# A change to a kernel

A Trainium2 kernel in Tile. Each change is traced through the code before it is run; then its result is given, and at the end why.

## The inputs

The reference program's inputs, by name, type and shape:

~~~text
x: float32 [4, 256, 256]
ctx_1024: float32 [4, 4096, 256]
L0_xattn_Wq1: float32 [256, 512]
L0_xattn_Wk1: float32 [256, 512]
L0_xattn_Wv1: float32 [256, 512]
L0_xattn_Wk2: float32 [256, 512]
L0_xattn_Wv2: float32 [256, 512]
L0_xattn_Wo: float32 [512, 256]
L0_xattn_bo: float32 [256]
L0_attn_ln_w: float32 [256]
L0_attn_ln_b: float32 [256]
L0_attn_r_w1: float32 [256, 128]
L0_attn_r_b1: float32 [128]
L0_attn_r_w2: float32 [128, 1]
L0_attn_r_b2: float32 [1]
L0_attn_Wq: float32 [256, 256]
L0_attn_bq: float32 [256]
L0_attn_Wk: float32 [256, 256]
L0_attn_bk: float32 [256]
L0_attn_Wv: float32 [256, 256]
L0_attn_bv: float32 [256]
L0_attn_Wo: float32 [256, 256]
L0_attn_bo: float32 [256]
L0_attn_in_w: float32 [256, 1024]
L0_attn_conv_w: float32 [512, 4]
L0_attn_conv_b: float32 [512]
L0_attn_xproj_w: float32 [512, 48]
L0_attn_dt_w: float32 [16, 512]
L0_attn_dt_b: float32 [512]
L0_attn_A_log: float32 [512, 16]
L0_attn_Dp: float32 [512]
L0_attn_out_w: float32 [512, 256]
L0_ffn_router_w: float32 [8, 256]
L0_ffn_w_gate: float32 [8, 512, 256]
L0_ffn_w_up: float32 [8, 512, 256]
L0_ffn_w_down: float32 [8, 256, 512]
~~~

## The kernel

This version passes the check below. Parts that the changes do not touch are left out, as marked.

~~~python
from contextlib import ExitStack
import concourse.bass as bass
import concourse.tile as tile
from concourse import mybir
from concourse.masks import make_identity
from concourse._compat import with_exitstack
F32 = mybir.dt.float32
AF = mybir.ActivationFunctionType
ALU = mybir.AluOpType
AX = mybir.AxisListType
PSUM = bass.MemoryType.PSUM
P = 128
B, T, D = 4, 256, 256
S = 4096
NT = B * T // P
KD = D // P
H, HD = 8, 64
INNER = H * HD
NKEY = S + T
NKT = NKEY // P
GK = 1024
NG = (NKEY + GK - 1) // GK
AH, AHD = 16, 16
KTOP = T // 4
NBOT = T - KTOP
DIN, DS, DC, DTR = 512, 16, 4, 16
NDT = DIN // P
NSS = B * NBOT
E, HID = 8, 512
NHC = HID // P
EPS = 1e-5
def bc(ap, axis, n):
    ap = ap.unsqueeze(axis)
    shape = list(ap.shape)
    shape[axis] = n
    return ap.to_broadcast(shape)
@with_exitstack
def perceiver_layer(ctx: ExitStack, tc: tile.TileContext, a: dict, out: bass.AP):
    nc = tc.nc
    const = ctx.enter_context(tc.tile_pool(name="const", bufs=1))
    resid = ctx.enter_context(tc.tile_pool(name="resid", bufs=1))
    small = ctx.enter_context(tc.tile_pool(name="small", bufs=2))
    x_sb = resid.tile([P, NT, D], F32, name="x_sb")
    nc.sync.dma_start(out=x_sb, in_=a["x"].rearrange("b (h p) d -> p (b h) d", p=P))
    ident = const.tile([P, P], F32, name="ident")
    make_identity(nc, ident)
    ones = const.tile([P, P], F32, name="ones")
    nc.gpsimd.memset(ones, 1.0)
    eps_t = const.tile([P, 1], F32, name="eps_t")
    nc.gpsimd.memset(eps_t, EPS)
    def row_bc(name):
        t = const.tile([P, D], F32, name=f"{name}_bc")
        nc.scalar.dma_start(out=t, in_=a[name].partition_broadcast(P))
        return t
    def col(pool, name, n):
        t = pool.tile([P, n], F32, name=f"{name}_col")
        nc.scalar.dma_start(out=t, in_=a[name].rearrange("(c p) -> p c", p=P))
        return t
    def rows(pool, name, n, m, q=None):
        t = pool.tile([P, n, m], F32, name=f"{name}_sb")
        (q or nc.scalar).dma_start(out=t, in_=a[name].rearrange("(c p) m -> p c m", p=P))
        return t
# ... lines 63 to 69 left out
    r_b2 = const.tile([P, 1], F32, name="r_b2_bc")
    nc.scalar.dma_start(out=r_b2, in_=a["r_b2"].partition_broadcast(P))
    def layernorm(dst, src):
        mv = small.tile([P, NT, 2], F32, name="mv")
        for t in range(NT):
            st = small.tile([P, 6], F32, name="st")
            nc.vector.bn_stats(out=st, in_=src[:, t, :])
            nc.vector.bn_aggr(out=mv[:, t, :], in_=st)
        rs = small.tile([P, NT], F32, name="rs")
        nc.scalar.activation(rs, mv[:, :, 1], AF.Sqrt, bias=eps_t)
        nc.vector.reciprocal(rs, rs)
        for t in range(NT):
            nc.vector.tensor_scalar(
                out=dst[:, t, :], in0=src[:, t, :], scalar1=mv[:, t, 0:1],
                scalar2=rs[:, t : t + 1], op0=ALU.subtract, op1=ALU.mult,
            )
    def transpose_tokens(psp, tag, dst, src):
        for c in range(KD):
            for t0 in range(0, NT, 4):
                pt = psp.tile([P, 512], F32, tag=tag, name="ptok")
                for j in range(4):
                    nc.tensor.transpose(
                        pt[:, j * P : (j + 1) * P], src[:, t0 + j, c * P : (c + 1) * P], ident
                    )
                nc.scalar.copy(dst[:, c, t0 * P : (t0 + 4) * P], pt)
    with ExitStack() as s1:
        wp = s1.enter_context(tc.tile_pool(name="xw", bufs=1))
        big = s1.enter_context(tc.tile_pool(name="xbig", bufs=1))
        ktp = s1.enter_context(tc.tile_pool(name="xkt", bufs=2))
        wk = s1.enter_context(tc.tile_pool(name="xwk", bufs=2))
        ps_s = s1.enter_context(tc.tile_pool(name="ps_s", bufs=2, space=PSUM))
        ps_t = s1.enter_context(tc.tile_pool(name="ps_t", bufs=2, space=PSUM))
        ps_o = s1.enter_context(tc.tile_pool(name="ps_o", bufs=1, space=PSUM))
        wq1 = rows(wp, "wq1", KD, INNER)
        wk2 = rows(wp, "wk2", KD, INNER)
        wv2 = rows(wp, "wv2", KD, INNER)
        wk1 = rows(wp, "wk1", KD, INNER)
        wv1 = rows(wp, "wv1", KD, INNER)
        wo = rows(wp, "xwo", NHC, D)
        bo_bc = row_bc("xbo")
        def load_ctx(b):
            t = big.tile([P, KD, S], F32, tag="ctxT", name="ctxT")
            for h in range(2):
                for c in range(KD):
                    cols = slice(h * (S // 2), (h + 1) * (S // 2))
                    nc.sync.dma_start(
                        out=t[:, c, cols], in_=a["ctxT"][b, c * P : (c + 1) * P, cols]
                    )
            return t
        ctxT = load_ctx(0)
        x1T = big.tile([P, KD, NT * P], F32, name="x1T")
        x1 = wk.tile([P, NT, D], F32, tag="oall", name="x1", bufs=1)
        layernorm(x1, x_sb)
        transpose_tokens(ps_t, "pt", x1T, x1)
        nc.gpsimd.tensor_tensor(x_sb, x_sb, bc(bo_bc, 1, NT), ALU.add)
        for b in range(B):
            if b:
                ctxT = load_ctx(b)
            tok = slice(b * T, (b + 1) * T)
            qT = wk.tile([P, H // 2, T], F32, name="qT")
            ps = ps_s.tile([P, GK], F32, tag="s", name="psq")
            for i in range(H // 2):
                for c in range(KD):
                    nc.tensor.matmul(
                        ps[:, i * T : (i + 1) * T], wq1[:, c, i * P : (i + 1) * P],
                        x1T[:, c, tok], start=(c == 0), stop=(c == KD - 1),
                    )
            nc.vector.tensor_scalar_mul(qT.rearrange("p i t -> p (i t)"), ps, HD ** -0.5)
            ao = wk.tile([P, 2, INNER], F32, name="ao")
            for half in range(2):
                hc = slice(half * 256, half * 256 + 256)
                vt = big.tile([P, NKT, 256], F32, tag="vt", name="vt")
                for k0 in range(0, NKT, 4):
                    n = min(4, NKT - k0)
                    ps = ps_s.tile([P, GK], F32, tag="s", name="psv")
                    for k in range(k0, k0 + n):
                        for c in range(KD):
                            if k < S // P:
                                lhsT, rhs = ctxT[:, c, k * P : (k + 1) * P], wv2[:, c, hc]
                            else:
                                t = 2 * b + k - S // P
                                lhsT, rhs = x1T[:, c, t * P : (t + 1) * P], wv1[:, c, hc]
                            nc.tensor.matmul(
                                ps[:, (k - k0) * 256 : (k - k0 + 1) * 256], lhsT, rhs,
                                start=(c == 0), stop=(c == KD - 1),
                            )
                    nc.vector.tensor_copy(
                        vt[:, k0 : k0 + n, :].rearrange("p k d -> p (k d)"), ps[:, : n * 256]
                    )
                nm = wk.tile([P, 2, 4, NG], F32, name="nm")
                ls = wk.tile([P, 2, 4, NG], F32, name="ls")
                oall = wk.tile([P, 2, 4, NG * HD], F32, tag="oall", name="oall", bufs=1)
                def project_keys(hp):
                    kt = ktp.tile([P, NKEY], F32, tag="kt", name="kt")
                    for g in range(NG):
                        w = min(GK, NKEY - g * GK)
                        ps = ps_s.tile([P, GK], F32, tag="s", name="psk")
                        for j in range(0, w, 512):
                            m = min(512, w - j)
                            for c in range(KD):
                                if g * GK < S:
                                    wt, rhs = wk2, ctxT[:, c, g * GK + j : g * GK + j + m]
                                else:
                                    wt, rhs = wk1, x1T[:, c, tok]
                                nc.tensor.matmul(
                                    ps[:, j : j + m], wt[:, c, hp * P : (hp + 1) * P], rhs,
                                    start=(c == 0), stop=(c == KD - 1),
                                )
                        nc.scalar.copy(kt[:, g * GK : g * GK + w], ps[:, :w])
                    return kt
                def scores(hp, qt, g, kt):
                    w = min(GK, NKEY - g * GK)
                    pss = [ps_s.tile([P, GK], F32, tag="s", name=f"pss{j}") for j in range(2)]
                    for c0 in range(0, w, 512):
                        m = min(512, w - c0)
                        for j in range(2):
                            r = slice(j * HD, (j + 1) * HD)
                            nc.tensor.matmul(
                                pss[j][:, c0 : c0 + m], qT[r, hp, qt * P : (qt + 1) * P],
                                kt[r, g * GK + c0 : g * GK + c0 + m], start=True, stop=True,
                            )
                    pr = []
                    for j in range(2):
                        h = (hp % 2) * 2 + j
                        nc.vector.tensor_reduce(
                            out=nm[:, qt, h, g : g + 1], in_=pss[j][:, :w], axis=AX.X,
                            op=ALU.max, negate=True,
                        )
                        p = wk.tile([P, GK], F32, tag=f"p{j}", name=f"p{j}")
                        nc.scalar.activation(
                            p[:, :w], pss[j][:, :w], AF.Exp, bias=nm[:, qt, h, g : g + 1],
                            accum_out=ls[:, qt, h, g : g + 1],
                        )
                        pr.append(p)
                    return pr
                evac = [0]
                def values(hp, qt, g, pr, po):
                    w = min(GK, NKEY - g * GK)
                    blocks = [(j, c0) for j in range(2) for c0 in range(0, w, 512)]
                    def turn(j, c0):
                        n = min(512, w - c0) // P
                        pt = ps_t.tile([P, 512], F32, tag="pt", name="pt")
                        for i in range(n):
                            nc.tensor.transpose(
                                pt[:, i * P : (i + 1) * P],
                                pr[j][:, c0 + i * P : c0 + (i + 1) * P], ident,
                            )
                        st = wk.tile([P, 512], F32, tag="pts", name="pts", bufs=4)
                        evac[0] += 1
                        if evac[0] % 2:
                            nc.vector.tensor_copy(st[:, : n * P], pt[:, : n * P])
                        else:
                            nc.scalar.copy(st[:, : n * P], pt[:, : n * P])
                        return st
                    def multiply(j, c0, st):
                        h = (hp % 2) * 2 + j
                        n = min(512, w - c0) // P
                        for i in range(n):
                            k = (g * GK + c0) // P + i
                            nc.tensor.matmul(
                                po[j][:, g * HD : (g + 1) * HD], st[:, i * P : (i + 1) * P],
                                vt[:, k, h * HD : (h + 1) * HD],
                                start=(c0 == 0 and i == 0), stop=(c0 + (i + 1) * P == w),
                            )
                    held = None
                    for j, c0 in blocks:
                        st = turn(j, c0)
                        if held is not None:
                            multiply(*held)
                        held = (j, c0, st)
                    multiply(*held)
                    if g == NG - 1:
                        for j in range(2):
                            h = (hp % 2) * 2 + j
                            nc.vector.tensor_copy(oall[:, qt, h, :], po[j])
                held = None
                for hp in (2 * half, 2 * half + 1):
                    kt = project_keys(hp)
                    for qt in range(2):
                        po = None
                        for g in range(NG):
                            pr = scores(hp, qt, g, kt)
                            if held is not None:
                                values(*held)
                            if po is None:
                                po = [
                                    ps_o.tile([P, NG * HD], F32, tag=f"o{j}", name=f"po{j}")
                                    for j in range(2)
                                ]
                            held = (hp, qt, g, pr, po)
                values(*held)
                nmf = nm.rearrange("p q h g -> p (q h) g")
                lsf = ls.rearrange("p q h g -> p (q h) g")
                mm = small.tile([P, 8], F32, name="mm")
                nc.vector.tensor_reduce(out=mm, in_=nmf, axis=AX.X, op=ALU.min)
                wg = small.tile([P, 8, NG], F32, name="wg")
                nc.vector.tensor_tensor(wg, bc(mm, 2, NG), nmf, ALU.subtract)
                nc.scalar.activation(wg, wg, AF.Exp)
                lw = small.tile([P, 8, NG], F32, name="lw")
                nc.vector.tensor_tensor(lw, wg, lsf, ALU.mult)
                ll = small.tile([P, 8], F32, name="ll")
                nc.vector.tensor_reduce(out=ll, in_=lw, axis=AX.X, op=ALU.add)
                nc.vector.reciprocal(ll, ll)
                nc.vector.tensor_tensor(wg, wg, bc(ll, 2, NG), ALU.mult)
                of = oall.rearrange("p q h (g d) -> p (q h g) d", g=NG)
                nc.gpsimd.tensor_tensor(
                    of, of, bc(wg.rearrange("p a g -> p (a g)"), 2, HD), ALU.mult
                )
                for qt in range(2):
                    nc.vector.tensor_reduce(
                        out=ao[:, qt, hc].rearrange("p (h d) -> p h d", h=4),
                        in_=oall[:, qt].rearrange("p h (g d) -> p h d g", g=NG),
                        axis=AX.X, op=ALU.add,
                    )
            for qt in range(2):
                pt = ps_t.tile([P, 512], F32, tag="pt", name="pao")
                for i in range(4):
                    nc.tensor.transpose(
                        pt[:, i * P : (i + 1) * P], ao[:, qt, i * P : (i + 1) * P], ident
                    )
                aoT = wk.tile([P, 512], F32, name="aoT")
                nc.scalar.copy(aoT, pt)
                ps = ps_s.tile([P, GK], F32, tag="s", name="psx")
                for i in range(4):
                    nc.tensor.matmul(
                        ps[:, :D], aoT[:, i * P : (i + 1) * P], wo[:, i, :],
                        start=(i == 0), stop=(i == 3),
                    )
                t = 2 * b + qt
                nc.vector.tensor_tensor(x_sb[:, t, :], x_sb[:, t, :], ps[:, :D], ALU.add)
    w2p = ctx.enter_context(tc.tile_pool(name="w2p", bufs=1))
# ... lines 301 to 311 left out
    dt_w = w2p.tile([DTR, DIN], F32, name="dt_w_sb")
# ... lines 313 to 318 left out
    with ExitStack() as s2:
        keep = s2.enter_context(tc.tile_pool(name="keep", bufs=1))
        ps_a = s2.enter_context(tc.tile_pool(name="ps_a", bufs=2, space=PSUM))
        ps_b = s2.enter_context(tc.tile_pool(name="ps_b", bufs=2, space=PSUM))
        ps_y = s2.enter_context(tc.tile_pool(name="ps_y", bufs=2, space=PSUM))
        uT = keep.tile([P, KD, NSS], F32, name="uT")
        aT = keep.tile([P, KD, B * KTOP], F32, name="aT")
        permT = keep.tile([P, NT, T], F32, name="permT")
        dsort = keep.tile([P, NT, D], F32, name="dsort")
        with tc.tile_pool(name="gate", bufs=1) as gp:
            xn = gp.tile([P, NT, D], F32, name="xn")
            layernorm(xn, x_sb)
            nc.gpsimd.tensor_tensor(x_sb, x_sb, xn, ALU.add)
            xn2 = gp.tile([P, NT, D], F32, name="xn2")
# ... lines 333 to 335 left out
            xnT = gp.tile([P, KD, NT * P], F32, name="xnT")
            transpose_tokens(ps_b, "b", xnT, xn2)
            hT = gp.tile([P, NT * P], F32, name="hT")
            ps = ps_a.tile([P, 2, 512], F32, tag="a", name="psh")
# ... lines 340 to 348 left out
            w2b = gp.tile([P, P], F32, name="w2b")
            nc.vector.tensor_copy(w2b, r_w2[:, 0, :].to_broadcast([P, P]))
            srow = gp.tile([P, B, T], F32, name="srow")
            ps = ps_a.tile([P, 2, 512], F32, tag="a", name="pssc")
# ... lines 353 to 359 left out
            diag = gp.tile([P, NT, P], F32, name="diag")
# ... lines 361 to 363 left out
            scol = gp.tile([P, B, 2], F32, name="scol")
# ... lines 365 to 367 left out
            rank = gp.tile([P, B, 2], F32, name="rank")
            for h in range(2):
                lower = gp.tile([P, T], F32, tag="lower", name="lower", bufs=2)
# ... lines 371 to 376 left out
                gt = gp.tile([P, B, T], F32, tag="gt", name="gt", bufs=2)
                eq = gp.tile([P, B, T], F32, tag="eq", name="eq", bufs=2)
# ... lines 379 to 383 left out
            top = gp.tile([P, B, 2], F32, name="top")
# ... lines 385 to 387 left out
            tri = gp.tile([P, P], F32, name="tri")
# ... lines 389 to 392 left out
            ps = ps_b.tile([P, 512], F32, tag="b", name="psn")
# ... lines 394 to 397 left out
            cnt = gp.tile([P, B, 2], F32, name="cnt")
            nc.vector.tensor_copy(cnt.rearrange("p b h -> p (b h)"), ps[:, 0:NT])
            nc.vector.tensor_tensor(cnt[:, :, 1], cnt[:, :, 1], ps[:, NT : NT + B], ALU.add)
            tokid = gp.tile([P, B, 2], F32, name="tokid")
# ... lines 402 to 405 left out
            low = gp.tile([P, B, 2], F32, name="low")
            nc.vector.tensor_tensor(low, tokid, cnt, ALU.subtract)
            pos = gp.tile([P, B, 2], F32, name="pos")
# ... lines 409 to 412 left out
            posid = gp.tile([P, T], F32, name="posid")
# ... lines 414 to 417 left out
            perm = gp.tile([P, NT, T], F32, name="perm")
# ... lines 419 to 421 left out
            for b in range(B):
                ps = ps_b.tile([P, 512], F32, tag="b", name="psg")
# ... lines 424 to 433 left out
                pt = ps_b.tile([P, 512], F32, tag="b", name="pspt")
# ... lines 435 to 443 left out
        with tc.tile_pool(name="att", bufs=1) as ap_, tc.tile_pool(name="att2", bufs=2) as ap2:
            hm1 = ap_.tile([P, 8], F32, name="hm1")
            hmask = ap_.tile([P, 8], F32, name="hmask")
# ... lines 447 to 454 left out
            qa = ap_.tile([P, KD, T], F32, name="qa")
            ka = ap_.tile([P, KD, T], F32, name="ka")
            for dst, wt, bias, s in ((qa, awq, bq, AHD ** -0.5), (ka, awk, bk, 1.0)):
                ps = ps_b.tile([P, 512], F32, tag="b", name="psqk")
# ... lines 459 to 470 left out
            for b in range(B):
                v = ap_.tile([P, AH // 2, 2, AHD], F32, name=f"vbd{b}")
                nc.gpsimd.memset(v, 0.0)
                ps = ps_b.tile([P, 512], F32, tag="b", name="psva")
# ... lines 475 to 490 left out
            for bp in range(B // 2):
                ps = ps_a.tile([P, 2, 512], F32, tag="a", name="psas")
                for j in range(2):
                    b = 2 * bp + j
                    for m in range(KD):
                        kbd = ap2.tile([P, 8, KTOP], F32, tag="kbd", name="kbd")
# ... lines 497 to 506 left out
                mx = ap2.tile([P, AH], F32, name="amx")
                nc.vector.tensor_reduce(out=mx, in_=sv, axis=AX.X, op=ALU.max)
                pa = ap2.tile([P, AH, KTOP], F32, name="pa")
                nc.vector.tensor_tensor(pa, sv, bc(mx, 2, KTOP), ALU.subtract)
                nc.scalar.activation(pa, pa, AF.Exp)
                sm = ap2.tile([P, AH], F32, name="asm")
                nc.vector.tensor_reduce(out=sm, in_=pa, axis=AX.X, op=ALU.add)
                nc.vector.reciprocal(sm, sm)
                pt = ps_a.tile([P, 2, 512], F32, tag="a", name="psat")
# ... lines 516 to 521 left out
                paT = ap2.tile([P, AH // 2, P], F32, name="paT")
# ... lines 523 to 525 left out
                po = ps_b.tile([P, 512], F32, tag="b", name="psao")
# ... lines 527 to 534 left out
                oa = ap2.tile([P, AH, AHD], F32, name="oa")
# ... lines 536 to 539 left out
                pt = ps_b.tile([P, 512], F32, tag="b", name="psoT")
# ... lines 541 to 544 left out
                oaT = ap2.tile([P, KD, P], F32, name="oaT")
                nc.scalar.copy(oaT.rearrange("p c q -> p (c q)"), pt[:, : KD * P])
                for j in range(2):
                    b = 2 * bp + j
                    pd = ps_b.tile([P, 512], F32, tag="b", name="psad")
# ... lines 550 to 558 left out
        with ExitStack() as s3:
            sp = s3.enter_context(tc.tile_pool(name="ssm", bufs=1))
            xc = sp.tile([P, NDT, NSS], F32, name="xc")
            zs = sp.tile([P, NDT, NSS], F32, name="zs")
            delta = sp.tile([P, NDT, NSS], F32, name="delta")
            projT = sp.tile([DTR + 2 * DS, NSS], F32, name="projT")
            sel = sp.tile([DTR + 2 * DS, 2 * DS, P], F32, name="sel")
# ... lines 566 to 570 left out
            HS = NSS // 2
            def halves(t):
                return t.rearrange("p (n m) -> p n m", n=2)
            with tc.tile_pool(name="pre", bufs=2) as pre:
                def in_proj(m):
                    ps = ps_a.tile([P, 2, 512], F32, tag="a", name="psin")
                    for n in range(2):
                        for c in range(KD):
                            nc.tensor.matmul(
                                ps[:, n, :HS], in_w[:, c, m * P : (m + 1) * P],
                                uT[:, c, n * HS : (n + 1) * HS],
                                start=(c == 0), stop=(c == KD - 1),
                            )
                    return ps
                for m in range(NDT):
                    ps = in_proj(m)
                    xi = pre.tile([P, B, DC - 1 + NBOT], F32, name="xi")
# ... lines 588 to 592 left out
                    acc = pre.tile([P, B, NBOT], F32, name="acc")
# ... lines 594 to 608 left out
                ps = ps_a.tile([P, 2, 512], F32, tag="a", name="pspr")
# ... lines 610 to 617 left out
                ev = pre.tile([P, NDT, NSS], F32, name="ev", bufs=1)
                for m in range(NDT):
                    ps = ps_a.tile([P, 2, 512], F32, tag="a", name="psdt")
# ... lines 621 to 635 left out
            bcp = s3.enter_context(tc.tile_pool(name="bcp", bufs=1))
            grp = s3.enter_context(tc.tile_pool(name="grp", bufs=2))
            SG = 4
            for bh in range(2):
                cols = slice(bh * HS, (bh + 1) * HS)
                bcs = []
                for o, name in ((0, "bb"), (DS, "cb")):
                    t = bcp.tile([P, DS, HS], F32, name=name)
                    for s in range(0, DS, 2):
                        ps = ps_a.tile([P, 2, 512], F32, tag="a", name="psbc")
# ... lines 646 to 653 left out
                for m in range(NDT):
                    du = grp.tile([P, HS], F32, name="du")
                    nc.vector.tensor_tensor(du, delta[:, m, cols], xc[:, m, cols], ALU.mult)
                    py = ps_y.tile([P, 512], F32, tag="y", name="py")
                    for s0 in range(0, DS, SG):
                        da = grp.tile([P, SG, HS], F32, name="da")
# ... lines 660 to 667 left out
                        db = grp.tile([P, SG, HS], F32, name="db")
# ... lines 669 to 671 left out
                        hs = grp.tile([P, SG, HS], F32, name="hs")
# ... lines 673 to 684 left out
                    yv = grp.tile([P, HS], F32, name="yv", bufs=1)
# ... lines 686 to 690 left out
                for b in (2 * bh, 2 * bh + 1):
                    for q, n in ((0, P), (1, NBOT - P)):
                        pd = ps_b.tile([P, 512], F32, tag="b", name="pssd")
# ... lines 694 to 700 left out
                    for h in range(2):
                        pd = ps_b.tile([P, 512], F32, tag="b", name="psback")
# ... lines 703 to 710 left out
    with ExitStack() as s4:
        fp = s4.enter_context(tc.tile_pool(name="ffn", bufs=1))
        fw = s4.enter_context(tc.tile_pool(name="ffw", bufs=3))
        fk = s4.enter_context(tc.tile_pool(name="ffk", bufs=3))
        ps_g = s4.enter_context(tc.tile_pool(name="ps_g", bufs=2, space=PSUM))
        ps_u = s4.enter_context(tc.tile_pool(name="ps_u", bufs=2, space=PSUM))
        ps_d = s4.enter_context(tc.tile_pool(name="ps_d", bufs=3, space=PSUM))
        def load_expert(e):
            ts = []
            for name, n, m in (("gateT", KD, HID), ("upT", KD, HID), ("downT", NHC, D)):
                t = fw.tile([P, n, m], F32, tag=name, name=name)
                nc.sync.dma_start(out=t, in_=a[name][e].rearrange("(c p) m -> p c m", p=P))
                ts.append(t)
            return ts
        experts = [load_expert(0)]
        routerT = rows(fp, "routerT", KD, E, nc.sync)
        x4T = fp.tile([P, KD, NT * P], F32, name="x4T")
        x4 = fp.tile([P, NT, D], F32, name="x4")
        layernorm(x4, x_sb)
        transpose_tokens(ps_d, "d", x4T, x4)
        lg = fp.tile([P, NT, E], F32, name="lg")
        ps = ps_d.tile([P, 512], F32, tag="d", name="pslg")
# ... lines 733 to 739 left out
        before = fp.tile([P, E, E], F32, name="before")
# ... lines 741 to 745 left out
        comb = fp.tile([P, NT, E], F32, name="comb")
        rk = fp.tile([P, NT, E], F32, name="rk")
        for t in range(NT):
            gt = fk.tile([P, E, E], F32, name="gt8")
            eq = fk.tile([P, E, E], F32, name="eq8")
# ... lines 751 to 757 left out
        mx = fp.tile([P, NT], F32, name="fmx")
# ... lines 759 to 762 left out
        sm = fp.tile([P, NT], F32, name="fsm")
# ... lines 764 to 767 left out
        for e in range(E):
# ... lines 769 to 771 left out
            hT = fp.tile([P, NHC, NT * P], F32, tag="hT", name="hTe", bufs=2)
            for n in range(2):
                nn = slice(n * 512, (n + 1) * 512)
                for m in range(NHC):
                    pg = ps_g.tile([P, 512], F32, tag="g", name="pg")
                    pu = ps_u.tile([P, 512], F32, tag="u", name="pu")
# ... lines 778 to 783 left out
                    sg = fk.tile([P, 512], F32, name="sg")
                    nc.scalar.activation(sg, pg, AF.Silu)
                    nc.vector.tensor_tensor(hT[:, m, nn], sg, pu, ALU.mult)
            for t in range(NT):
                pd = ps_d.tile([P, 512], F32, tag="d", name="pde")
# ... lines 789 to 818 left out
def kernel(**inputs):
# ... lines 820 to 824 left out
    for name, v in _layout({k: np.asarray(v) for k, v in inputs.items()}).items():
        v = np.ascontiguousarray(v)
        arrays[f"in_{name}"] = v
        args[name] = nc.dram_tensor(
            f"in_{name}", v.shape, mybir.dt.from_np(v.dtype), kind="ExternalInput"
        ).ap()
    out = nc.dram_tensor("out", (B, T, D), F32, kind="ExternalOutput").ap()
# ... lines 832 to 835 left out
~~~

## The check

Each version is built for the chip and then run in the instruction-level simulator with its race detector on. The run must end, and the outputs must be finite and agree with the reference within bounds. A version can fail by a data race, a semaphore race, a deadlock, NaN or inf, wrong values, a read of memory that it has not written, or a refusal by the build. The simulator fills memory that was never written with NaN and refuses most reads of bytes that still belong to an earlier tile. Tile gives a tile its slot at its first write; tiles of one tag take their slots in the order in which the code first writes them, while other ready work may be reordered; a deadlock over slots is found when the kernel is built.

## Change 1, to the kernel above

~~~diff
--- before.py
+++ after.py
@@ -17,9 +17,6 @@
 H, HD = 8, 64
 INNER = H * HD
 NKEY = S + T
-NKT = NKEY // P
-GK = 1024
-NG = (NKEY + GK - 1) // GK
 AH, AHD = 16, 16
 KTOP = T // 4
 NBOT = T - KTOP
@@ -92,211 +89,264 @@
                         pt[:, j * P : (j + 1) * P], src[:, t0 + j, c * P : (c + 1) * P], ident
                     )
                 nc.scalar.copy(dst[:, c, t0 * P : (t0 + 4) * P], pt)
+    QK = NKEY // 4
+    SQ = S // 4
+    CK = 512
+    NCH = S // CK
+    OFF = 149
+    PIECES = ((0, 363), (363, 875), (875, QK))
+    NHP = H // 2
+    NG = B * NHP
+    NJ = QK // 32
     with ExitStack() as s1:
-        wp = s1.enter_context(tc.tile_pool(name="xw", bufs=1))
-        big = s1.enter_context(tc.tile_pool(name="xbig", bufs=1))
-        ktp = s1.enter_context(tc.tile_pool(name="xkt", bufs=2))
+        xs = s1.enter_context(tc.tile_pool(name="xs", bufs=1))
+        ctp = s1.enter_context(tc.tile_pool(name="xctx", bufs=4))
         wk = s1.enter_context(tc.tile_pool(name="xwk", bufs=2))
-        ps_s = s1.enter_context(tc.tile_pool(name="ps_s", bufs=2, space=PSUM))
-        ps_t = s1.enter_context(tc.tile_pool(name="ps_t", bufs=2, space=PSUM))
+        ps_s = s1.enter_context(tc.tile_pool(name="ps_s", bufs=1, space=PSUM))
         ps_o = s1.enter_context(tc.tile_pool(name="ps_o", bufs=1, space=PSUM))
-        wq1 = rows(wp, "wq1", KD, INNER)
-        wk2 = rows(wp, "wk2", KD, INNER)
-        wv2 = rows(wp, "wv2", KD, INNER)
-        wk1 = rows(wp, "wk1", KD, INNER)
-        wv1 = rows(wp, "wv1", KD, INNER)
-        wo = rows(wp, "xwo", NHC, D)
+        ps_m = s1.enter_context(tc.tile_pool(name="ps_m", bufs=1, space=PSUM))
+        def load_weights(G):
+            hp = G % NHP
+            t = wk.tile([P, 5, KD, P], F32, tag="wh", name="wh")
+            for i, name in enumerate(("wq1", "wk2", "wv2", "wk1", "wv1")):
+                nc.sync.dma_start(
+                    out=t[:, i],
+                    in_=a[name].rearrange("(c p) m -> p c m", p=P)[:, :, hp * P : (hp + 1) * P],
+                )
+            return t
+        def load_ctx(b, g):
+            t = ctp.tile([P, KD, CK], F32, tag="ctx", name="ctx")
+            nc.sync.dma_start(
+                out=t,
+                in_=a["ctxT"][b].rearrange("(c p) k -> p c k", p=P)[:, :, g * CK : (g + 1) * CK],
+            )
+            return t
+        weights = {0: load_weights(0)}
+        wo = xs.tile([P, NHC, D], F32, name="xwo_sb")
         bo_bc = row_bc("xbo")
-        def load_ctx(b):
-            t = big.tile([P, KD, S], F32, tag="ctxT", name="ctxT")
-            for h in range(2):
-                for c in range(KD):
-                    cols = slice(h * (S // 2), (h + 1) * (S // 2))
-                    nc.sync.dma_start(
-                        out=t[:, c, cols], in_=a["ctxT"][b, c * P : (c + 1) * P, cols]
-                    )
-            return t
-        ctxT = load_ctx(0)
-        x1T = big.tile([P, KD, NT * P], F32, name="x1T")
-        x1 = wk.tile([P, NT, D], F32, tag="oall", name="x1", bufs=1)
+        x1T = xs.tile([P, KD, NT * P], F32, name="x1T")
+        x1 = wk.tile([P, NT, D], F32, tag="pt0", name="x1")
         layernorm(x1, x_sb)
-        transpose_tokens(ps_t, "pt", x1T, x1)
+        transpose_tokens(ps_m, "m", x1T, x1)
         nc.gpsimd.tensor_tensor(x_sb, x_sb, bc(bo_bc, 1, NT), ALU.add)
-        for b in range(B):
-            if b:
-                ctxT = load_ctx(b)
-            tok = slice(b * T, (b + 1) * T)
-            qT = wk.tile([P, H // 2, T], F32, name="qT")
-            ps = ps_s.tile([P, GK], F32, tag="s", name="psq")
-            for i in range(H // 2):
+        dm = xs.tile([P, 32], F32, name="dm")
+        nc.vector.tensor_reduce(
+            out=dm, in_=ident.rearrange("p (c i) -> p i c", c=4), axis=AX.X, op=ALU.add
+        )
+        kts, qTs, vts, sus, sps, nbs, pts, pos, aos, lss = ({} for _ in range(10))
+        m2s, nms = {}, {}
+        def keys_out(G, k0, ps):
+            n = ps.shape[1] // 4
+            nc.scalar.copy(
+                kts[G][:, :, k0 : k0 + n].rearrange("p q (k i) -> p q k i", i=32),
+                ps.rearrange("p (k q i) -> p q k i", q=4, i=32),
+            )
+        def k_chunk(G, g):
+            b = G // NHP
+            if g == 0:
+                kts[G] = wk.tile([P, 4, QK], F32, tag="kt", name="kt")
+            ct = load_ctx(b, g)
+            ps = ps_m.tile([P, 512], F32, tag="m", name="psk")
+            for c in range(KD):
+                nc.tensor.matmul(
+                    ps, weights[G][:, 1, c, :], ct[:, c, :],
+                    start=(c == 0), stop=(c == KD - 1),
+                )
+            keys_out(G, g * (CK // 4), ps)
+        def k_self(G):
+            tok = slice(G // NHP * T, (G // NHP + 1) * T)
+            ps = ps_m.tile([P, 512], F32, tag="m", name="psks")
+            for i, w in ((0, 3), (1, 0)):
                 for c in range(KD):
                     nc.tensor.matmul(
-                        ps[:, i * T : (i + 1) * T], wq1[:, c, i * P : (i + 1) * P],
-                        x1T[:, c, tok], start=(c == 0), stop=(c == KD - 1),
-                    )
-            nc.vector.tensor_scalar_mul(qT.rearrange("p i t -> p (i t)"), ps, HD ** -0.5)
-            ao = wk.tile([P, 2, INNER], F32, name="ao")
+                        ps[:, i * T : (i + 1) * T], weights[G][:, w, c, :], x1T[:, c, tok],
+                        start=(c == 0), stop=(c == KD - 1),
+                    )
+            keys_out(G, SQ, ps[:, :T])
+            qTs[G] = wk.tile([P, T], F32, tag="qT", name="qT")
+            nc.scalar.activation(qTs[G], ps[:, T:], AF.Copy, scale=HD ** -0.5)
+        def v_chunk(G, g):
+            b = G // NHP
+            n = 4 if g < NCH else 2
+            v = wk.tile([P, 4, P], F32, tag="v", name="v", bufs=NCH + 1)
+            ps = ps_m.tile([P, 512], F32, tag="m", name="psv")
+            if g < NCH:
+                ct = load_ctx(b, g)
+            for i in range(n):
+                for c in range(KD):
+                    if g < NCH:
+                        lhsT, w = ct[:, c, i * P : (i + 1) * P], 2
+                    else:
+                        lhsT, w = x1T[:, c, b * T + i * P : b * T + (i + 1) * P], 4
+                    nc.tensor.matmul(
+                        ps[:, i * P : (i + 1) * P], lhsT, weights[G][:, w, c, :],
+                        start=(c == 0), stop=(c == KD - 1),
+                    )
+            nc.scalar.copy(
+                v[:, :n, :].rearrange("p k d -> p (k d)"), ps[:, : n * P]
+            )
+            vts[G, g] = v
+        def scores(n):
+            G, s = divmod(n, 8)
+            sus[n] = [
+                ps_s.tile([P, 3 * 512], F32, tag=f"s{j}", name=f"su{j}") for j in range(2)
+            ]
+            for lo, hi in PIECES:
+                for q in range(4):
+                    for j in range(2):
+                        r = slice(j * HD, (j + 1) * HD)
+                        nc.tensor.matmul(
+                            sus[n][j][q * 32 : (q + 1) * 32, OFF + lo : OFF + hi],
+                            qTs[G][r, s * 32 : (s + 1) * 32], kts[G][r, q, lo:hi],
+                            start=True, stop=True,
+                        )
+        def copy_max(n):
+            nms[n] = wk.tile([P, 2], F32, tag="nm", name="nm")
+            sps[n] = [
+                wk.tile([P, QK], F32, tag=f"sp{j}", name=f"sp{j}") for j in range(2)
+            ]
+            for j in range(2):
+                nc.vector.tensor_scalar(
+                    out=sps[n][j], in0=sus[n][j][:, OFF : OFF + QK], scalar1=1.0, scalar2=None,
+                    op0=ALU.mult, op1=ALU.max, accum_out=nms[n][:, j : j + 1],
+                )
+        def stat_turn(n):
+            st = sus[n][1][:2, OFF + QK : OFF + QK + P]
+            nc.tensor.transpose(st, nms[n], ident)
+            m2s[n] = wk.tile([2, 32], F32, tag="m2", name="m2")
+            nc.vector.tensor_reduce(
+                out=m2s[n], in_=st.rearrange("p (q i) -> p i q", q=4), axis=AX.X, op=ALU.max,
+                negate=True,
+            )
+        def stat_back(n):
+            st = sus[n][1][:, OFF + QK + P : OFF + QK + P + 2]
+            for q in range(4):
+                nc.tensor.matmul(
+                    st[q * 32 : (q + 1) * 32, :], m2s[n], ident[:2, :2], start=True, stop=True,
+                )
+            nbs[n] = wk.tile([P, 2], F32, tag="nb", name="nb")
+            nc.vector.tensor_copy(nbs[n], st)
+        def exps(n):
+            G, s = divmod(n, 8)
+            b, hp = divmod(G, NHP)
+            if n % 32 == 0:
+                lss[b] = wk.tile([P, NHP, 8, 2], F32, tag="ls", name="ls")
+            for j in range(2):
+                nc.scalar.activation(
+                    sps[n][j], sps[n][j], AF.Exp, bias=nbs[n][:, j : j + 1],
+                    accum_out=lss[b][:, hp, s, j : j + 1],
+                )
+        def turn(n, j):
+            m, i = divmod(n, 4)
+            if i == 0:
+                pts[m, j] = wk.tile([P, 4, QK], F32, tag=f"pt{j}", name=f"pt{j}")
+            nc.vector.transpose(pts[m, j][:, i, :], sps[n][j])
+        def values(m, j0, j1):
+            if j0 == 0:
+                pos[m] = ps_o.tile([P, P], F32, tag="o", name="po")
+            for k in range(j0, j1):
+                for j in range(2):
+                    nc.tensor.matmul(
+                        pos[m][j * HD : (j + 1) * HD, :],
+                        vts[m // 2, k // 4][:, k % 4, j * HD : (j + 1) * HD],
+                        pts[m, j][:, :, k * 32 : (k + 1) * 32],
+                        start=(k == 0), stop=(k == NJ - 1),
+                    )
+            if j1 == NJ:
+                G, half = divmod(m, 2)
+                b, hp = divmod(G, NHP)
+                if m % 8 == 0:
+                    aos[b] = wk.tile([P, NHP, T], F32, tag="ao", name="ao", bufs=1)
+                nc.vector.tensor_copy(aos[b][:, hp, half * P : (half + 1) * P], pos[m])
+                if m % 8 == 7:
+                    later.extend(finish_batch(b))
+        def finish_batch(b):
+            def sums():
+                ps = ps_m.tile([P, 512], F32, tag="m", name="psl")
+                nc.tensor.matmul(
+                    ps[:32, :64], dm, lss[b].rearrange("p h s j -> p (h s j)"),
+                    start=True, stop=True,
+                )
+                rl = wk.tile([32, NHP, 8, 2], F32, tag="rl", name="rl", bufs=1)
+                nc.vector.reciprocal(rl.rearrange("p h s j -> p (h s j)"), ps[:32, :64])
+                lss[b] = rl
+            def scale(hp):
+                dg = wk.tile([32, 2, 8, 32], F32, tag="dg", name="dg", bufs=1)
+                for j in range(2):
+                    nc.gpsimd.tensor_tensor(
+                        dg[:, j], bc(lss[b][:, hp, :, j], 2, 32), bc(dm[:32, :], 1, 8), ALU.mult
+                    )
+                ps = ps_m.tile([P, 512], F32, tag="m", name="psr")
+                for j in range(2):
+                    nc.tensor.matmul(
+                        ps[j * HD : (j + 1) * HD, :T], ones[:32, :HD],
+                        dg[:, j].rearrange("p s i -> p (s i)"), start=True, stop=True,
+                    )
+                nc.vector.tensor_tensor(aos[b][:, hp, :], aos[b][:, hp, :], ps[:, :T], ALU.mult)
+            def project(half):
+                ps = ps_m.tile([P, 512], F32, tag="m", name="psx")
+                for hp in range(NHP):
+                    nc.tensor.matmul(
+                        ps[:, :D], aos[b][:, hp, half * P : (half + 1) * P], wo[:, hp, :],
+                        start=(hp == 0), stop=(hp == NHP - 1),
+                    )
+                t = 2 * b + half
+                nc.vector.tensor_tensor(x_sb[:, t, :], x_sb[:, t, :], ps[:, :D], ALU.add)
+            yield sums
+            for hp in range(NHP):
+                yield lambda hp=hp: scale(hp)
             for half in range(2):
-                hc = slice(half * 256, half * 256 + 256)
-                vt = big.tile([P, NKT, 256], F32, tag="vt", name="vt")
-                for k0 in range(0, NKT, 4):
-                    n = min(4, NKT - k0)
-                    ps = ps_s.tile([P, GK], F32, tag="s", name="psv")
-                    for k in range(k0, k0 + n):
-                        for c in range(KD):
-                            if k < S // P:
-                                lhsT, rhs = ctxT[:, c, k * P : (k + 1) * P], wv2[:, c, hc]
-                            else:
-                                t = 2 * b + k - S // P
-                                lhsT, rhs = x1T[:, c, t * P : (t + 1) * P], wv1[:, c, hc]
-                            nc.tensor.matmul(
-                                ps[:, (k - k0) * 256 : (k - k0 + 1) * 256], lhsT, rhs,
-                                start=(c == 0), stop=(c == KD - 1),
-                            )
-                    nc.vector.tensor_copy(
-                        vt[:, k0 : k0 + n, :].rearrange("p k d -> p (k d)"), ps[:, : n * 256]
-                    )
-                nm = wk.tile([P, 2, 4, NG], F32, name="nm")
-                ls = wk.tile([P, 2, 4, NG], F32, name="ls")
-                oall = wk.tile([P, 2, 4, NG * HD], F32, tag="oall", name="oall", bufs=1)
-                def project_keys(hp):
-                    kt = ktp.tile([P, NKEY], F32, tag="kt", name="kt")
-                    for g in range(NG):
-                        w = min(GK, NKEY - g * GK)
-                        ps = ps_s.tile([P, GK], F32, tag="s", name="psk")
-                        for j in range(0, w, 512):
-                            m = min(512, w - j)
-                            for c in range(KD):
-                                if g * GK < S:
-                                    wt, rhs = wk2, ctxT[:, c, g * GK + j : g * GK + j + m]
-                                else:
-                                    wt, rhs = wk1, x1T[:, c, tok]
-                                nc.tensor.matmul(
-                                    ps[:, j : j + m], wt[:, c, hp * P : (hp + 1) * P], rhs,
-                                    start=(c == 0), stop=(c == KD - 1),
-                                )
-                        nc.scalar.copy(kt[:, g * GK : g * GK + w], ps[:, :w])
-                    return kt
-                def scores(hp, qt, g, kt):
-                    w = min(GK, NKEY - g * GK)
-                    pss = [ps_s.tile([P, GK], F32, tag="s", name=f"pss{j}") for j in range(2)]
-                    for c0 in range(0, w, 512):
-                        m = min(512, w - c0)
-                        for j in range(2):
-                            r = slice(j * HD, (j + 1) * HD)
-                            nc.tensor.matmul(
-                                pss[j][:, c0 : c0 + m], qT[r, hp, qt * P : (qt + 1) * P],
-                                kt[r, g * GK + c0 : g * GK + c0 + m], start=True, stop=True,
-                            )
-                    pr = []
-                    for j in range(2):
-                        h = (hp % 2) * 2 + j
-                        nc.vector.tensor_reduce(
-                            out=nm[:, qt, h, g : g + 1], in_=pss[j][:, :w], axis=AX.X,
-                            op=ALU.max, negate=True,
-                        )
-                        p = wk.tile([P, GK], F32, tag=f"p{j}", name=f"p{j}")
-                        nc.scalar.activation(
-                            p[:, :w], pss[j][:, :w], AF.Exp, bias=nm[:, qt, h, g : g + 1],
-                            accum_out=ls[:, qt, h, g : g + 1],
-                        )
-                        pr.append(p)
-                    return pr
-                evac = [0]
-                def values(hp, qt, g, pr, po):
-                    w = min(GK, NKEY - g * GK)
-                    blocks = [(j, c0) for j in range(2) for c0 in range(0, w, 512)]
-                    def turn(j, c0):
-                        n = min(512, w - c0) // P
-                        pt = ps_t.tile([P, 512], F32, tag="pt", name="pt")
-                        for i in range(n):
-                            nc.tensor.transpose(
-                                pt[:, i * P : (i + 1) * P],
-                                pr[j][:, c0 + i * P : c0 + (i + 1) * P], ident,
-                            )
-                        st = wk.tile([P, 512], F32, tag="pts", name="pts", bufs=4)
-                        evac[0] += 1
-                        if evac[0] % 2:
-                            nc.vector.tensor_copy(st[:, : n * P], pt[:, : n * P])
-                        else:
-                            nc.scalar.copy(st[:, : n * P], pt[:, : n * P])
-                        return st
-                    def multiply(j, c0, st):
-                        h = (hp % 2) * 2 + j
-                        n = min(512, w - c0) // P
-                        for i in range(n):
-                            k = (g * GK + c0) // P + i
-                            nc.tensor.matmul(
-                                po[j][:, g * HD : (g + 1) * HD], st[:, i * P : (i + 1) * P],
-                                vt[:, k, h * HD : (h + 1) * HD],
-                                start=(c0 == 0 and i == 0), stop=(c0 + (i + 1) * P == w),
-                            )
-                    held = None
-                    for j, c0 in blocks:
-                        st = turn(j, c0)
-                        if held is not None:
-                            multiply(*held)
-                        held = (j, c0, st)
-                    multiply(*held)
-                    if g == NG - 1:
-                        for j in range(2):
-                            h = (hp % 2) * 2 + j
-                            nc.vector.tensor_copy(oall[:, qt, h, :], po[j])
-                held = None
-                for hp in (2 * half, 2 * half + 1):
-                    kt = project_keys(hp)
-                    for qt in range(2):
-                        po = None
-                        for g in range(NG):
-                            pr = scores(hp, qt, g, kt)
-                            if held is not None:
-                                values(*held)
-                            if po is None:
-                                po = [
-                                    ps_o.tile([P, NG * HD], F32, tag=f"o{j}", name=f"po{j}")
-                                    for j in range(2)
-                                ]
-                            held = (hp, qt, g, pr, po)
-                values(*held)
-                nmf = nm.rearrange("p q h g -> p (q h) g")
-                lsf = ls.rearrange("p q h g -> p (q h) g")
-                mm = small.tile([P, 8], F32, name="mm")
-                nc.vector.tensor_reduce(out=mm, in_=nmf, axis=AX.X, op=ALU.min)
-                wg = small.tile([P, 8, NG], F32, name="wg")
-                nc.vector.tensor_tensor(wg, bc(mm, 2, NG), nmf, ALU.subtract)
-                nc.scalar.activation(wg, wg, AF.Exp)
-                lw = small.tile([P, 8, NG], F32, name="lw")
-                nc.vector.tensor_tensor(lw, wg, lsf, ALU.mult)
-                ll = small.tile([P, 8], F32, name="ll")
-                nc.vector.tensor_reduce(out=ll, in_=lw, axis=AX.X, op=ALU.add)
-                nc.vector.reciprocal(ll, ll)
-                nc.vector.tensor_tensor(wg, wg, bc(ll, 2, NG), ALU.mult)
-                of = oall.rearrange("p q h (g d) -> p (q h g) d", g=NG)
-                nc.gpsimd.tensor_tensor(
-                    of, of, bc(wg.rearrange("p a g -> p (a g)"), 2, HD), ALU.mult
-                )
-                for qt in range(2):
-                    nc.vector.tensor_reduce(
-                        out=ao[:, qt, hc].rearrange("p (h d) -> p h d", h=4),
-                        in_=oall[:, qt].rearrange("p h (g d) -> p h d g", g=NG),
-                        axis=AX.X, op=ALU.add,
-                    )
-            for qt in range(2):
-                pt = ps_t.tile([P, 512], F32, tag="pt", name="pao")
-                for i in range(4):
-                    nc.tensor.transpose(
-                        pt[:, i * P : (i + 1) * P], ao[:, qt, i * P : (i + 1) * P], ident
-                    )
-                aoT = wk.tile([P, 512], F32, name="aoT")
-                nc.scalar.copy(aoT, pt)
-                ps = ps_s.tile([P, GK], F32, tag="s", name="psx")
-                for i in range(4):
-                    nc.tensor.matmul(
-                        ps[:, :D], aoT[:, i * P : (i + 1) * P], wo[:, i, :],
-                        start=(i == 0), stop=(i == 3),
-                    )
-                t = 2 * b + qt
-                nc.vector.tensor_tensor(x_sb[:, t, :], x_sb[:, t, :], ps[:, :D], ALU.add)
+                yield lambda half=half: project(half)
+        later = []
+        with tc.manual_schedule():
+            for g in range(NCH):
+                k_chunk(0, g)
+            k_self(0)
+            nc.sync.dma_start(out=wo, in_=a["xwo"].rearrange("(c p) m -> p c m", p=P))
+            N = 8 * NG
+            for n in range(N + 5):
+                G, s = divmod(n, 8)
+                if n < N:
+                    scores(n)
+                if 1 <= n <= N:
+                    exps(n - 1)
+                if n < N:
+                    copy_max(n)
+                chunks = []
+                if s == 0 and G + 1 < NG:
+                    weights[G + 1] = load_weights(G + 1)
+                    chunks = [lambda: k_chunk(G + 1, 0), lambda: k_chunk(G + 1, 1)]
+                elif 1 <= s <= 4 and G < NG:
+                    chunks = [lambda: v_chunk(G, 2 * s - 2), lambda: v_chunk(G, 2 * s - 1)]
+                    if s == 4:
+                        chunks.append(lambda: v_chunk(G, NCH))
+                elif s >= 5 and G + 1 < NG:
+                    chunks = [
+                        lambda: k_chunk(G + 1, 2 * s - 8), lambda: k_chunk(G + 1, 2 * s - 7)
+                    ]
+                    if s == 7:
+                        chunks.append(lambda: k_self(G + 1))
+                m, p = divmod(n - 5, 4)
+                if n >= 5:
+                    values(m, 8 * p, 8 * p + 4)
+                if chunks:
+                    chunks[0]()
+                if n >= 5:
+                    values(m, 8 * p + 4, 8 * p + 8 if p < 3 else NJ)
+                if n < N:
+                    stat_turn(n)
+                if 1 <= n <= N:
+                    turn(n - 1, 0)
+                for f in chunks[1:]:
+                    f()
+                if n < N:
+                    stat_back(n)
+                if 1 <= n <= N:
+                    turn(n - 1, 1)
+                if later:
+                    later.pop(0)()
+            for f in later:
+                f()
     w2p = ctx.enter_context(tc.tile_pool(name="w2p", bufs=1))
     awq = rows(w2p, "awq", KD, D)
     awk = rows(w2p, "awk", KD, D)
~~~

### Trace

1. Hunks, in order.
 - Constants: `NKT`, `GK` and `NG` leave the module. Local `QK`=1088, `SQ`=1024, `CK`=512, `NCH`=8, `OFF`=149, `NHP`=4, `NG`=16, `NJ`=34 arrive.
 - Pools: `xs`, `xctx` (4 bufs), `wk` (2 bufs); PSUM `ps_s` (tags s0, s1), `ps_o` (o), `ps_m` (m), all bufs=1.
 - Loads: per-group weights (tag wh) and context chunks (tag ctx); `wo` is loaded later; `x1` shares tag pt0.
 - Projections: `k_chunk`, `k_self`, `v_chunk` touch kt, qT, v (9 bufs) and bank m.
 - Attention: `scores`, `copy_max`, `stat_turn`, `stat_back`, `exps`, `turn`, `values` touch s0/s1, nm, sp0/1, m2, nb, ls, pt0/1, o, ao (bufs=1).
 - Batch end: `finish_batch` touches m, rl, dg, ao, x_sb.
 - Driver: everything in the pipeline is under `tc.manual_schedule()`.

2. PSUM. `3 * 512` fp32 is 3 banks; two tags make 6, plus o and m makes 8 of 8. Does a score matmul cross a bank? Pieces start at 149, 512 and 1024 and end at 512, 1024 and 1237. Each stays in one bank. The statistics use columns 1237:1365 and 1365:1367, inside 1536. The PSUM page of the Trainium skill limits a matmul output to one bank, and all of these keep to it.

3. SBUF per partition, visible part: kt 34816, pt0 and pt1 69632, sp 17408, v 18432, wh 10240, qT 2048, ctx 16384, ao 4096, dg 2048, wo 4096, x1T 8192, x_sb 8192, small ones about 1 KiB. That is near 197,000 bytes against about 208 KiB (212,992). Constants are partly left out, so the full total cannot be formed; about 16 KB remains for them.

4. Key layout. `keys_out` puts key 128k+32q+i at kt[:, q, 32k+i]. The scores for q land on partitions 32q..32q+31, one per query. The 32x32 block transpose then gives partition 32q+i, column 32k+t, so partitions run over key mod 128 and block k is v block k. `values` with k=33 reads chunk 8, index 1, and `v_chunk(G, 8)` writes n=2 blocks, so 0 and 1 are written. The mapping agrees.

5. Maxima. `copy_max` gives a per-partition max over a quarter of the keys. The transpose yields [2,128], the reduce over q gives [2,32] negated, and four K=2 matmuls return it to all four quadrants. Only after that does `exps(n)` run, in the next trip, with `bias=nbs[n]`. The denominators sum over q through `dm`, an identity folded to [128,32]. The GpSimd multiply reads `rl` and `dm`, both SBUF. Are the operands legal? Each PSUM read is on VectorE or ScalarE, one PSUM input at most.

6. s0/s1 with one slot: `scores(n+1)` writes after `copy_max(n)`, `stat_turn(n)` and `stat_back(n)`, all issued in trip n. No later instruction is needed for the release. The two heads of a step go to different tiles, hence different banks, so the row tiles at rows 0 and 64 do not share a bank.

7. v with 9 slots. In trip n=8G+1, `values(2G-1, 0, 4)` is the last reader of v(G-1,0), then `chunks[0]` writes v(G,0) in its slot. `values(2G-1,4,8)` frees v(G-1,1) before `v_chunk(G,1)`. At n=8G+4, blocks 24..27 come before chunk 6, and 28..33 before chunks 7 and 8. First readers of group G start at n=8G+5. The order holds. The lambdas bind G and s late but run in the same trip.

8. pt with 2 slots: pt(m) is first written by `turn` at n=4m+1, after the last `values` of m-2 at n=4m. All four of its slices exist by n=4m+4, and `values(m)` begins at 4m+5. kt(G+1) is first written at n=8G, when scores of G-1 have been issued through 8G-1. wh(G+1) at n=8G follows the last use of weights G-1 at 8G-4 at the latest. These close.

9. ao with one slot. The lines are `aos[b] = wk.tile([P, NHP, T], F32, tag="ao", name="ao", bufs=1)` under `if m % 8 == 0`, written by the `tensor_copy` when `j1 == NJ`, and read by `scale` and `project`. When does the second tile get its first write, and when does the first tile get its last read?
 - m=7, p=3 is n-5=31, so n=36. There `later.extend(finish_batch(0))` queues seven items: sums, scale 0..3, project 0, 1.
 - One `later.pop(0)()` runs at the end of each trip: n=36 sums, 37 scale 0, 38 scale 1, 39 scale 2, 40 scale 3, 41 project 0, 42 project 1.
 - m=8, p=3 is n-5=35, so n=40. `values(8, 28, 34)` runs in the middle of trip 40, before its pop. It makes `aos[1]` and issues `nc.vector.tensor_copy(aos[b][:, hp, ...], pos[m])`.

 So the first write of ao(1) is issued before scale 3, project 0 and project 1 of ao(0), and the tag has a single slot.

10. Can that order be undone? The copy needs the slot, released only after project 1's matmuls read `aos[0]`. Those need scale 3's `tensor_tensor` on `aos[0][:, 3, :]`, which is a VectorE instruction placed after the waiting copy. The Trainium skill's TensorE and PSUM pages give VectorE a strict FIFO queue, so scale 3 cannot pass the copy. A scheduler that reorders ready work could pull scale 3 ahead, but these lines stand inside `with tc.manual_schedule():`, whose name and the hand-interleaved driver indicate that the written order is kept. In that order the cycle is copy → slot → project 1 → scale 3 → copy.

11. Does the last batch escape it? For b=3 no ao(4) exists, and the remaining items run in `for f in later`. The same clash recurs at n=72 and n=104. ls and rl: ls has two slots and ls(b+2) starts at n=32b+65, after sums at 32b+36. rl and dg of batch b end by n=42+32b, before the next sums. Only ao is too shallow.

12. Weighing. Layout, banks and the other rings close; no read of unwritten bytes shows. The one fault is the ao slot, wanted in trip 40 while its holder is read until trip 42. With the written order kept it is met on every run, at slot assignment in the build. The remaining doubt is how far `manual_schedule` holds the order. The forecast is a deadlock.

Verdict before the run: it deadlocks (chance of passing: 9 in 100).

### Result

The version deadlocked.

~~~text
DeadlockException: Deadlock detected!
Tile ao_3592 (needed by I-3593, InstTensorCopy from kernel.py::260) is waiting for a slot of tag 'ao' (without tag= or offset=, a tile's tag is its name) of pool 'xwk' (bufs=1); all of that tag's slots are held by ao_885.
Tile ctx_3848 (needed by I-3849, InstDMACopy from kernel.py::119) is waiting for a slot of tag 'ctx' (without tag= or offset=, a tile's tag is its name) of pool 'xctx' (bufs=4); all of that tag's slots are held by ctx_3662, ctx_3688, ctx_3756, ctx_3781.
If the tiles on a line above must be live at the same time, raise bufs= for their tag or give some of them another tag.
  line 882, in kernel: with tile.TileContext(nc) as tc:
~~~

## Trying a fix

Steps 9 and 10 found it: ao_3592, wanted by copy I-3593 in trip 40, is ao(1), and ao_885 is ao(0) in the sole slot. The ctx_3848 line likely follows from it: values(9, 0, 4) needs bank o from that copy. Tag ao needs two slots.

~~~diff
--- before.py
+++ after.py
@@ -257,5 +257,5 @@
                 b, hp = divmod(G, NHP)
                 if m % 8 == 0:
-                    aos[b] = wk.tile([P, NHP, T], F32, tag="ao", name="ao", bufs=1)
+                    aos[b] = wk.tile([P, NHP, T], F32, tag="ao", name="ao", bufs=2)
                 nc.vector.tensor_copy(aos[b][:, hp, half * P : (half + 1) * P], pos[m])
                 if m % 8 == 7:
~~~

ao(1) takes the second slot in trip 40. ao(2) starts in trip 72 and ao(3) in trip 104, long after ao(0) and ao(1) are last read in trips 42 and 74. The slot adds 4096 bytes per partition to step 3's estimate, inside its roughly 16 KB margin, though left-out constants share that. The context ring should drain once the copy runs. The remaining risk is wrong values or a race that the build failure hid. Chance of passing: 86 in 100.

The patched version passed the check.

The run confirms that a second slot for tag `ao` cures the fault, and that no further one failed the check; the patched version was not run on a chip. It adds no ordering and keeps the deferred projections, giving up only 4096 bytes per partition. The link from the stuck copy to the context ring fits the pass, but no run isolated it. The printed code shows no other ring to mend.

## Why change 1 failed

The rule that decides the case is that a tile takes its slot at its first write, so in a fixed order every last use of the old tile must be reachable without passing that write. It comes from the check and the message. Before the change, `ao` had the two slots of its pool, and each batch's projection was written in line before the next batch began.

On a chip. The build stops while the instructions are being ordered, so no program exists and nothing reaches a chip.

The trace in hindsight. The forecast was right, and steps 9 and 10 decided it; their trips hold when recounted. Step 10 rested partly on the name `manual_schedule` for the claim that the written order is kept; the deadlock fits that, since no reordering rescued the copy. Step 3 could not form the SBUF total, constants being left out; the pass of the patched version shows that the extra slot fits. The trace did not foresee the second waiting tile, in the context ring, which likely follows from the first.

To carry over. When deferred work is drained a few items per loop trip in a fixed schedule, count the trip of each tile's last deferred reader against the trip, and the place within it, of the first write of the tile that takes its slot: the next tile of the tag with one slot, and for `ao` here the second next with two. A reader that stands later must not depend on that write, through its data or through its engine's order.
